# A change to a kernel

A Trainium2 kernel in raw Bass. Each change is traced through the code before it is run; then its result is given, and at the end why.

## The inputs

From the reference program:

~~~python
kernel_name = 'mk_recurrent_d4_jaxref_r8_c3e849'
~~~

The reference program's inputs, by name, type and shape:

~~~text
L0_attn_hidden_states: float32 [16, 256, 128]
L0_attn_alpha: float32 [1, 1, 128]
L0_attn_fc_w: float32 [128, 128]
L0_attn_fc_b: float32 [128]
L0_attn_fc_r_w: float32 [128, 128]
L0_attn_fc_r_b: float32 [128]
L0_attn_fc_i_w: float32 [128, 128]
L0_attn_fc_i_b: float32 [128]
L0_attn_fc_gate_w: float32 [128, 128]
L0_attn_fc_gate_b: float32 [128]
L0_attn_norm_w: float32 [128]
L0_attn_norm2_w: float32 [128]
L0_attn_mlp_gate_w: float32 [384, 128]
L0_attn_mlp_gate_b: float32 [384]
L0_attn_mlp_fc_w: float32 [384, 128]
L0_attn_mlp_fc_b: float32 [384]
L0_attn_out_w: float32 [128, 384]
L0_attn_out_b: float32 [128]
L0_ffn_wqkv: float32 [2, 128, 1536]
L0_ffn_q_scale: float32 [2, 64]
L0_ffn_k_scale: float32 [2, 64]
L0_ffn_wo: float32 [2, 512, 128]
L0_ffn_ln_g: float32 [2, 128]
L0_ffn_ln_b: float32 [2, 128]
L0_ffn_w1: float32 [2, 128, 682]
L0_ffn_b1: float32 [2, 682]
L0_ffn_w2: float32 [2, 341, 128]
L0_ffn_b2: float32 [2, 128]
L1_attn_w_attn: float32 [384, 128]
L1_attn_w_proj: float32 [128, 128]
L1_ffn_Wg: float32 [128, 8]
L1_ffn_bg: float32 [8]
L1_ffn_W1: float32 [8, 128, 512]
L1_ffn_b1: float32 [8, 512]
L1_ffn_W2: float32 [8, 512, 128]
L1_ffn_b2: float32 [8, 128]
L2_attn_Wqa: float32 [128, 64]
L2_attn_Wqb: float32 [64, 128]
L2_attn_Wkva: float32 [128, 32]
L2_attn_Wkvb: float32 [32, 64]
L2_attn_Wout: float32 [128, 128]
L2_attn_bout: float32 [128]
L2_ffn_W1: float32 [512, 128]
L2_ffn_b1: float32 [512]
L2_ffn_W2: float32 [128, 512]
L2_ffn_b2: float32 [128]
L3_attn_W_kv: float32 [128, 32]
L3_attn_g_kv: float32 [32]
L3_attn_W_kdec: float32 [32, 128]
L3_attn_W_vdec: float32 [32, 128]
L3_attn_W_q: float32 [128, 64]
L3_attn_W_qdec: float32 [64, 128]
L3_attn_W_krope: float32 [128, 512]
L3_attn_W_qrope: float32 [64, 512]
L3_attn_W_o: float32 [128, 128]
L3_ffn_w_freq_real: float32 [128, 128]
L3_ffn_w_freq_imag: float32 [128, 128]
L3_ffn_bias: float32 [128]
~~~

## The kernel

This version passes the check below. Parts that the changes do not touch are left out, as marked.

~~~python
from contextlib import ExitStack
import numpy as np
import concourse.bass as bass
from concourse import mybir
ALU = mybir.AluOpType
ACT = mybir.ActivationFunctionType
AX = mybir.AxisListType
F32 = mybir.dt.float32
BF16 = mybir.dt.bfloat16
I32, U32 = mybir.dt.int32, mybir.dt.uint32
P = 128
B, L = 16, 256
N = B * L
TILE = 512
NT = N // TILE
# ... lines 16 to 24 stand in the diff
FCH = [(0, 128), (128, 128), (256, 128)]
NEXP, EH = 8, 512
BIG = -1e30
CREDIT = 3
def const_cast():
    i = np.arange(P)
    ident = np.eye(P)
# ... lines 32 to 40 left out
    parts = [("ident", ident), ("causal_q", causal), ("causal_k", causal.T), ("local_q0", local_q0),
# ... lines 42 to 49 left out
def const_local_rope():
    half = np.arange(0, D64, 2, dtype=np.float32)
# ... lines 52 to 54 left out
    base = (half.astype(np.float64) + 0.4 * D64) / (1.4 * D64)
# ... lines 56 to 78 left out
def const_alibi():
# ... lines 80 to 88 left out
    rows = np.stack([hi, mid, lo]).reshape(3, -1)
    ones = np.ones_like(rows)
    return np.concatenate([ones, -rows], 0), np.concatenate([rows, ones], 0)
def widths(parts):
    at, where = 0, {}
    for name, n in parts:
        where[name] = (at, n)
        at += n
    return where, at
CAST = widths([(n, a.shape[1]) for n, a in const_cast()])
CONF = widths([(n, a.shape[1]) for n, a in const_f32()])
DH = [d * 1 + h * D8 for d in range(D8) for h in range(H16)]
W_L0A = widths([("fc", P), ("fr", P), ("fi", P), ("gate", P), ("mg", 3 * P), ("mf", 3 * P), ("mo", 3 * P), ("fc_b", 1),
                ("fr_b", 1), ("fi_b", 1), ("gate_b", 1), ("norm", 1), ("norm2", 1), ("alpha", 1), ("mo_b", 1),
                ("mg_b", 3), ("mf_b", 3)])
W_L0F = widths([("wq", 512), ("wk", 512), ("wv", 512), ("wo", 512), ("w1", 2 * HID),
# ... lines 105 to 112 stand in the diff
W_L3 = widths([("wkv", 32), ("gkv", 1), ("kd", P), ("vd", P), ("qT", P), ("qd", P), ("qr", 512), ("kr", 512), ("wo", P),
               ("cos", 4 * L), ("sin", 4 * L), ("dc", P), ("ds", P), ("dsn", P), ("dcm", P), ("dsm", P), ("fr", P),
               ("fi", P), ("fb", 1)])
def pack(tile, where):
    def part(name, lo=0, n=None, rows=P):
        at, width = where[name]
        n = width - lo if n is None else n
        return tile[0:rows, at + lo:at + lo + n]
    return part
class Core:
    pass
def at_least(eng, sem, value):
    if isinstance(value, int) and value <= 0:
        return
    eng.wait_ge(sem, value)
# ... lines 128 to 131 left out
        for lag, stage in stages:
            if 0 <= i - lag < NT:
                stage(i - lag)
def layer_norm(k, call, src, dst, shift=False, affine=None, gate=None):
    nc, s = k.nc, k.s
    base = call * NT
    cols = lambda t: slice(t * TILE, (t + 1) * TILE)
    with ExitStack() as ctx:
# ... lines 140 to 142 left out
        hs = ctx.enter_context(nc.sbuf_tensor(f"ln_hs{call}", [P, U, TILE], F32)) if shift else None
        block = ctx.enter_context(nc.Block())
        if shift or gate is not None:
            @block.gpsimd
            def _(pool):
                if shift:
                    rows = hs[64:128, :, :].rearrange("p u (b l) -> p (u b) l", l=L)
                    nc.gpsimd.memset(rows[:, :, 0:1], 0.0).then_inc(s.ln_zero, 1)
                    pool.wait_ge(s.ln_zero, k.shifts + 1)
                for t in range(NT):
                    if shift:
                        pool.wait_ge(s.ln_free, base + t + 1)
# ... lines 155 to 160 left out
        def _(pe):
            def centre(t):
                pe.wait_ge(s.ln_free, base + t + 1)
# ... lines 164 to 171 left out
            def variance(t):
                pe.wait_ge(s.ln_squared, base + t + 1)
# ... lines 174 to 177 left out
        def _(act):
# ... lines 179 to 181 left out
            def square(t):
                act.wait_ge(s.ln_centred, base + t + 1)
                nc.scalar.activation(sq[:, t % U, :], k.ps[:, t % U, :], ACT.Square).then_inc(s.ln_squared, 1)
            def rsqrt(t):
                act.wait_ge(s.ln_var, base + t + 1)
                nc.scalar.activation(rs[:, t % U, :], k.ps[:, U + t % U, :], ACT.Abs_reciprocal_sqrt, bias=k.eps5[:, 0:1]
                                     ).then_inc(s.ln_rstd, 1)
            def square_root(t):
                act.wait_ge(s.ln_rstd, base + t + 1)
# ... lines 191 to 193 left out
        def _(dve):
# ... lines 195 to 201 left out
            def shifted(t):
                if shift:
                    dve.wait_ge(s.ln_free, base + t + 1)
# ... lines 205 to 207 left out
            def exact(t):
                u = t % U
                dve.wait_ge(s.ln_rstd2, base + t + 1)
                nc.vector.scalar_tensor_tensor(out=y2[:, u, :], in0=k.ps[:, U + u, :], scalar=1e-5, in1=y2[:, u, :],
                                               op0=ALU.add, op1=ALU.mult).then_inc(s.ln_vy2, 1)
                dve.wait_ge(s.ln_vy2, base + t + 1)
                nc.vector.scalar_tensor_tensor(out=rs[:, u, :], in0=y2[:, u, :], scalar=-3.0, in1=rs[:, u, :],
                                               op0=ALU.add, op1=ALU.mult).then_inc(s.ln_exact, 1)
                dve.wait_ge(s.ln_exact, base + t + 1)
                nc.vector.scalar_tensor_tensor(out=dst[:, cols(t)], in0=rs[:, u, :], scalar=-0.5, in1=k.ps[:, u, :],
                                               op0=ALU.mult, op1=ALU.mult).then_inc(s.ln_free, 1)
                if affine:
                    dve.wait_ge(s.ln_free, base + U + t + 1)
# ... lines 221 to 225 left out
def rms_norm(k, call, src, dst, weight, rows=P, mean="mean", before=None):
    nc, s = k.nc, k.s
    base = call * NT
    cols = lambda t: slice(t * TILE, (t + 1) * TILE)
    with ExitStack() as ctx:
# ... lines 231 to 234 left out
        block = ctx.enter_context(nc.Block())
        x = lambda t: k.ps[0:rows, t % U, :] if before else src[:, cols(t)]
        @block.tensor
        def _(pe):
            def product(t):
                if before:
                    pe.wait_ge(s.rms_free, base + t + 1)
                    nc.tensor.matmul(k.ps[0:rows, t % U, :], before[0], before[1][:, cols(t)], start=True, stop=True
                                     ).then_inc(s.rms_product, 1)
            def square_mean(t):
                pe.wait_ge(s.rms_squared, base + t + 1)
                nc.tensor.matmul(k.ps[0:rows, U + t % U, :], k.cf(mean, rows=rows, n=rows), sq[0:rows, t % U, :],
                                 start=True, stop=True).then_inc(s.rms_mean, 1)
            norm_steps(pe, (0, product), (1, square_mean))
        @block.scalar
        def _(act):
            def square(t):
                act.wait_ge(s.rms_free, base + t + 1)
                if before:
                    act.wait_ge(s.rms_product, t + 1)
                nc.scalar.activation(sq[0:rows, t % U, :], x(t), ACT.Square).then_inc(s.rms_squared, 1)
            def rsqrt(t):
                act.wait_ge(s.rms_mean, base + t + 1)
                nc.scalar.activation(rs[0:rows, t % U, :], k.ps[0:rows, U + t % U, :], ACT.Abs_reciprocal_sqrt,
                                     bias=k.eps6[0:rows, 0:1]).then_inc(s.rms_rstd, 1)
            def square_root(t):
                act.wait_ge(s.rms_rstd, base + t + 1)
                nc.scalar.activation(y2[0:rows, t % U, :], rs[0:rows, t % U, :], ACT.Square).then_inc(s.rms_rstd2, 1)
            norm_steps(act, (0, square), (2, rsqrt), (2, square_root))
        @block.vector
        def _(dve):
            nc.vector.tensor_scalar(wh[0:rows, :], weight, -0.5, None, ALU.mult).then_inc(s.rms_weight, 1)
            dve.wait_ge(s.rms_weight, call + 1)
            def exact(t):
                u = t % U
                dve.wait_ge(s.rms_rstd2, base + t + 1)
                nc.vector.scalar_tensor_tensor(out=y2[0:rows, u, :], in0=k.ps[0:rows, U + u, :], scalar=1e-6,
                                               in1=y2[0:rows, u, :], op0=ALU.add, op1=ALU.mult).then_inc(s.rms_vy2, 1)
# ... lines 273 to 282 left out
    base = call * NT
# ... lines 284 to 287 left out
        block = ctx.enter_context(nc.Block())
# ... lines 289 to 360 left out
def recurrent_mixer(k, w, work):
    nc, s = k.nc, k.s
    XN, S, Y = k.XN, k.S, k.Y
# ... lines 364 to 367 left out
    sp = outer.enter_context(nc.sbuf_tensor("mix_sp", [P, 6], F32))
    with ExitStack() as ctx:
        ig = ctx.enter_context(nc.sbuf_tensor("mix_i", [P, 2, TILE], F32))
        block = ctx.enter_context(nc.Block())
        @block.tensor
        def _(pe):
            with pe.Fori(0, NT // 2) as turn:
                i = turn * 2
                for u in range(2):
                    pe.wait_ge(s.mix_used, i + u + 1)
                    for n, name in enumerate(("fr", "fi", "fc")):
                        nc.tensor.matmul(k.ps[:, 2 * n + u, :], w(name), Hb[:, tok(i + u)], start=True, stop=True
                                         ).then_inc(s.mix_product, 1)
        @block.scalar
        def _(act):
            nc.scalar.activation(sp[:, 0:1], w("alpha"), ACT.Abs).then_inc(s.sp_step, 1)
            act.wait_ge(s.sp_step, 1)
            nc.scalar.activation(sp[:, 1:2], sp[:, 0:1], ACT.Exp, scale=-1.0).then_inc(s.sp_step, 1)
            act.wait_ge(s.sp_step, 2)
            nc.scalar.activation(sp[:, 2:3], sp[:, 1:2], ACT.Ln, bias=k.cf("ones", n=1)).then_inc(s.sp_step, 1)
            with act.Fori(0, NT // 2) as turn:
                i = turn * 2
                for u in range(2):
                    act.wait_ge(s.mix_product, 3 * (i + u) + 2)
                    nc.scalar.activation(R[:, tok(i + u)], k.ps[:, u, :], ACT.Sigmoid, bias=w("fr_b"))
                    nc.scalar.activation(ig[:, u, :], k.ps[:, 2 + u, :], ACT.Sigmoid, bias=w("fi_b")
                                         ).then_inc(s.mix_sigmoid, 1)
# ... lines 395 to 412 left out
        block = ctx.enter_context(nc.Block())
        @block.tensor
        def _(pe):
            for t in range(NT):
                nc.tensor.matmul(k.ps[:, t, :], w("gate"), Hb[:, t * TILE:(t + 1) * TILE], start=True, stop=True
                                 ).then_inc(s.gate_product, 1)
        @block.scalar
        def _(act):
            act.wait_ge(s.sp_coef, 1)
            for c in range(NC):
                cols = slice(c * 2 * TILE, (c + 1) * 2 * TILE)
                nc.scalar.activation(R[:, cols], R[:, cols], ACT.Exp, scale=sp[:, 4:5]).then_inc(s.decay, 1)
            for c in range(NC):
                act.wait_ge(s.decay2, c + 1)
                nc.scalar.activation(a2[:, c, :], a2[:, c, :], ACT.Sqrt, scale=-1.0, bias=k.cf("ones", n=1)
                                     ).then_inc(s.keep, 1)
            for t in range(NT):
                act.wait_ge(s.gate_product, t + 1)
                nc.scalar.activation(GT[:, t * TILE:(t + 1) * TILE], k.ps[:, t, :], ACT.Gelu, bias=w("gate_b")
                                     ).then_inc(s.gate_ready, 1)
        @block.gpsimd
        def _(pool):
            for c in range(NC):
                cols = slice(c * 2 * TILE, (c + 1) * 2 * TILE)
                pool.wait_ge(s.decay, c + 1)
                nc.gpsimd.tensor_tensor(a2[:, c, :], R[:, cols], R[:, cols], ALU.mult).then_inc(s.decay2, 1)
            for t in range(NT):
                cols = slice(t * TILE, (t + 1) * TILE)
                pool.wait_ge(s.gated, t + 1)
                nc.gpsimd.tensor_tensor(Uv[:, cols], Uv[:, cols], XN[:, cols], ALU.add).then_inc(s.hs2, 1)
# ... lines 443 to 475 left out
def live(i, lag):
    return not isinstance(i, int) or 0 <= i - lag < B
# ... lines 478 to 480 left out
LA_VALUE_LAG, LA_RING = 1, 2
LA_SCALED_FIRST = 2
LA_MAX_AT = 6
POOL_SCALED = [(1, 0, 0), (1, 1, 1), (1, 2, 0), (1, 3, 1), (0, 0, 0), (0, 1, 1)]
def local_attention(k, layer, w, rope, X0, Yd):
    nc, s, ps = k.nc, k.s, k.ps
    row0 = layer * B
# ... lines 488 to 490 left out
    with ExitStack() as ctx:
        sb = lambda n, shape, dt=F32: ctx.enter_context(nc.sbuf_tensor(f"la{layer}_{n}", shape, dt))
# ... lines 493 to 508 left out
        pr = sb("pr", [P, LA_RING, 320])
# ... lines 510 to 512 left out
        block = ctx.enter_context(nc.Block())
# ... lines 514 to 562 left out
        def _(pe):
# ... lines 564 to 593 left out
                nc.tensor.matmul(ps[:, 4, 0:128], k.cb("ident"), k.cb("local_q0"), start=False, stop=True)
                nc.tensor.matmul(ps[:, 4, 128:320], q[:, 128:256], kk[:, 64:256], start=True, stop=False)
                nc.tensor.matmul(ps[:, 4, 128:320], k.cb("ident"), k.cb("local_q1"), start=False, stop=True
                                 ).then_inc(s.la_score, 1)
# ... lines 598 to 605 left out
                nc.tensor.matmul(ps[:, 5, 0:192], k.cb("ident"), k.cb("local_k0"), start=False, stop=False)
                nc.tensor.matmul(ps[:, 5, 0:192], sel, mT[:, n, 0:192], start=False, stop=True)
                nc.tensor.matmul(ps[:, 5, 192:320], kk[:, 128:256], q[:, 128:256], start=True, stop=False)
                nc.tensor.matmul(ps[:, 5, 192:320], k.cb("ident"), k.cb("local_k0", 0, P), start=False, stop=False)
# ... lines 610 to 629 left out
                    nc.tensor.matmul(ps[:, 2 + q, :], hs[:, n, q * P:(q + 1) * P], w("wv"), start=True, stop=True
                                     ).then_inc(s.la_vprod, 1)
            def turn(i, half):
# ... lines 633 to 637 left out
                for c in range(2):
                    for q in range(2):
                        at = c * L + q * P
# ... lines 641 to 645 left out
                    m = nc.tensor.matmul(ps[:, 6, 0:L], w("wo", c * P, P), oT[:, c, :], start=(c == 0), stop=(c == 3))
# ... lines 647 to 654 left out
            def step(i, n):
                for x in range(H8):
                    if live(i, 0) and x in LA_PRODUCTS:
                        product(i, n, LA_PRODUCTS[x])
                    row = 1 if x >= LA_MAX_AT else 2
# ... lines 660 to 665 left out
                    row = 3 if x >= LA_VALUE_LAG else 4
# ... lines 667 to 722 left out
        def _(dve):
# ... lines 724 to 751 left out
            def step(i, n):
                b = row0 + i
                for x in range(H8):
# ... lines 755 to 767 left out
                    row = 1 if x >= LA_MAX_AT else 2
# ... lines 769 to 792 left out
                    if live(i, 1) and x in (2, 3):
                        half = own[:LA_SCALED_FIRST] if x == 2 else own[LA_SCALED_FIRST:]
# ... lines 795 to 804 left out
            rows_pipeline(dve, step, 4, NS)
# ... lines 806 to 811 stand in the diff
        sb = lambda n, shape, dt=F32: ctx.enter_context(nc.sbuf_tensor(f"at{call}_{n}", shape, dt))
        a = Core()
        a.value_from = value_from
        a.row0, a.rd0, a.slots = row0, rd0, slots
        a.value_row = 1 if slots > 2 else 2
        xv = sb("xv", [a.value_from[0], slots, L])
        a.Qs = sb("qs", [P, slots, H16 * L], stack_dt)
        a.Ks = sb("ks", [P, slots, H16 * L], stack_dt)
        V = sb("v", [P, slots, 2, 2, 8 * GW + GW])
        nm = sb("nm", [P, 2, H16])
# ... lines 822 to 828 stand in the diff
        def heads(n, q, parity, half):
            lo = 4 * GW * parity + GW // 2 * half
# ... lines 831 to 837 left out
        block = ctx.enter_context(nc.Block())
# ... lines 839 to 873 left out
        def _(pool):
            nc.gpsimd.memset(a.Ks[:], 0.0).then_inc(s.at_zeroed, 1)
# ... lines 876 to 882 left out
            m.then_inc(s.at_init, 1)
# ... lines 884 to 892 stand in the diff
                            r = slice(32 * g, 32 * g + 32)
# ... lines 894 to 904 left out
        def _(pe):
# ... lines 906 to 939 left out
                nc.tensor.matmul(o[:, 0:128], k.cb("ident"), k.cb("causal_q"), start=False, stop=True)
                nc.tensor.matmul(o[:, 128:384], q[:, 128:256], kk[:, 0:256], start=True, stop=False)
                nc.tensor.matmul(o[:, 256:384], k.cb("ident"), k.cb("causal_q"), start=False, stop=True
                                 ).then_inc(s.at_score, 1)
            def keyed(i, n, h):
                u = H16 * (row0 + i) + h
                if h == 0:
                    pe.wait_ge(s.at_mt, row0 + i + 1)
                at_least(pe, s.at_prob, u - 1)
                q, kk = a.Qs[:, n, h * L:(h + 1) * L], a.Ks[:, n, h * L:(h + 1) * L]
# ... lines 950 to 962 stand in the diff
                    pe.wait_ge(s.at_vread, row0 + i + 1)
# ... lines 964 to 970 stand in the diff
            def step(i, n):
                for x in range(H16):
                    if live(i, 0) and x % ROUND == 0 and x // ROUND < rounds:
                        product(i, n, x // ROUND)
                    if live(i, 3) and x == 1:
# ... lines 976 to 982 stand in the diff
                    if live(i, a.value_row) and x == 7:
# ... lines 984 to 988 left out
        def _(act):
            a.act_init(act)
# ... lines 991 to 1009 stand in the diff
                    if live(i, 3) and x == 1:
                        act.wait_ge(s.at_shift, b - 2)
# ... lines 1012 to 1018 stand in the diff
                            m = nc.scalar.copy(sums[32 * g:32 * g + 32, :], raw[r:r + 32, g % 2 * L:(g % 2 + 1) * L])
# ... lines 1020 to 1033 left out
        def _(dve):
            nc.vector.memset(a.Qs[:], 0.0).then_inc(s.at_zeroed, 1)
            def step(i, n):
                b = row0 + i
                for x in range(H16):
                    if live(i, 2):
                        dve.wait_ge(s.at_score, H16 * (b - 2) + x + 1)
                        if x == 0:
                            at_least(dve, s.at_m2, 3 * (b - 2))
                        nc.vector.tensor_reduce(nm[:, 0, x:x + 1], ps[:, 2 + x % 2, 0:128], AX.X, ALU.max, negate=True)
                        nc.vector.tensor_reduce(nm[:, 1, x:x + 1], ps[:, 2 + x % 2, 128:384], AX.X, ALU.max,
# ... lines 1045 to 1051 stand in the diff
                        dve.wait_ge(s.at_out, b - 3)
                        to = k.S[:, bass.ds((i - 4) * L, L)]
# ... lines 1054 to 1060 left out
                if live(i, 2):
                    c = 3 * (b - 2)
                    dve.wait_ge(s.at_max, H16 * (b - 1))
# ... lines 1064 to 1066 left out
                    nc.vector.tensor_copy(m2[:, :, 0:H16], nb[:]).then_inc(s.at_m2, 1)
# ... lines 1068 to 1071 left out
def split_stacks(k, a, sb, name):
    nc, s = k.nc, k.s
    a.parts = sb("parts", [P, 3, 2 * L], BF16)
# ... lines 1075 to 1087 left out
    def leading(act, i, src):
        at_least(act, s.at_scratch, 32 * (a.row0 + i))
        nc.scalar.copy(a.parts[:, 0, :], src).then_inc(s.at_hi, 1)
# ... lines 1091 to 1094 left out
    def middle(act, i):
        act.wait_ge(s.at_res, a.row0 + i + 1)
        nc.scalar.copy(a.parts[:, 1, :], a.res[:]).then_inc(s.at_mid, 1)
    def last(pool, i):
        pool.wait_ge(s.at_mid, a.row0 + i + 1)
        nc.gpsimd.tensor_tensor(a.parts[:, 2, :], a.res[:], a.parts[:, 1, :], ALU.subtract).then_inc(s.at_parts, 1)
    a.leading, a.rest, a.middle, a.last = leading, rest, middle, last
def alibi_attention(k, w, alibi):
    nc, s, ps = k.nc, k.s, k.ps
    def make(a, sb):
        split_stacks(k, a, sb, "alibi")
        half = H16 * L // 2
        rows16 = sb("alibi", [P, half], BF16)
        parts = [(j, c, slice(32 * j + 64 * c, 32 * j + 64 * c + 6)) for j in range(2) for c in range(2)]
        a.pool_round = lambda pool, i, n, x: a.last(pool, i) if x == 6 else None
        def load(sp):
            for j, c, r in parts:
                sp.dma_start(k.Y[r, 0:half], alibi[j][:, c * half:(c + 1) * half]).then_inc(s.alibi_loaded, 16)
# ... lines 1113 to 1122 stand in the diff
            nc.scalar.copy(rows16[:], k.Y[:, 0:half]).then_inc(s.alibi_cast, 1)
        a.act_init = cast
        def product(i, n, r):
            nc.tensor.matmul(ps[:, 0, 0:L], w("wq"), k.XN[:, bass.ds(i * L, L)], start=True, stop=True)
            return nc.tensor.matmul(ps[:, 0, L:2 * L], w("wk"), k.XN[:, bass.ds(i * L, L)], start=True, stop=True)
# ... lines 1128 to 1143 left out
    nc, s, ps = k.nc, k.s, k.ps
# ... lines 1145 to 1179 left out
def latent_attention(k, w, fold, kvn):
    nc, s, ps = k.nc, k.s, k.ps
    def make(a, sb):
        ta, tb = sb("ta", [P, 2, 2 * L]), sb("tb", [P, 2, 2 * L])
        qk = sb("parts", [P, 2, 5, L])
# ... lines 1185 to 1230 left out
        def pool_round(pool, i, n, x):
            p = x // ROUND
            if x % ROUND == 2 and 1 <= p < 5:
# ... lines 1234 to 1236 left out
                    at_least(pool, s.at_scratch, 32 * (a.row0 + i))
                nc.gpsimd.tensor_tensor(qk[:, (p - 1) // 2, 1 + c:4 + c:2, :], ta[:, e, :].rearrange("p (a t) -> p a t", a=2),
# ... lines 1239 to 1245 stand in the diff
    XN = k.XN
    tokens = k.Y
    sorted_in = nc.dram_tensor("experts_in", (XT * P, P), F32).ap()
    sorted_out = nc.dram_tensor("experts_out", (XT * P, P), F32).ap()
    by_tile = lambda dram, lo, hi: dram[lo * P:hi * P, :].rearrange("(t p) d -> p t d", p=P)
    with ExitStack() as ctx:
# ... lines 1252 to 1257 stand in the diff
        gs = sb("gs", [P, NCH, NEXP])
        best = sb("best", [P, NCH])
        pick = sb("pick", [P, NCH])
        at = sb("at", [P, NCH, NEXP])
        hot = sb("hot", [P, NCH, NEXP])
# ... lines 1263 to 1280 left out
        hr = sb("hr", [P, 2, EH])
        hT = sb("ht", [P, 2, EH])
# ... lines 1283 to 1291 stand in the diff
                nc.gpsimd.iota(count_i[:], [[1, XT]], base=0, channel_multiplier=0).then_inc(s.moe_iota, 1)
                for e in range(NEXP):
# ... lines 1294 to 1304 left out
                                                 tokens[:, c * P:(c + 1) * P], None).then_inc(s.moe_scattered, 16)
                pool.wait_ge(s.moe_scattered, 16 * NCH)
# ... lines 1307 to 1313 stand in the diff
                    m = nc.tensor.transpose(ps[:, 0, c * NEXP:(c + 1) * NEXP], scores[:, c * P:(c + 1) * P],
                                            k.cf("identf", n=NEXP, rows=NEXP))
# ... lines 1316 to 1327 left out
                nc.tensor.matmul(ps[:, 0, n:2 * n], k.cf("before"), flat, start=True, stop=True
                                 ).then_inc(s.moe_prefix, 1)
            @block.scalar
            def _(act):
# ... lines 1332 to 1338 stand in the diff
            @block.vector
            def _(dve):
                n = NCH * NEXP
# ... lines 1342 to 1404 left out
            def _(sp):
                for j in range(2):
                    sp.dma_start(xs[:, cuts[j]:cuts[j + 1], :], by_tile(sorted_in, cuts[j], cuts[j + 1])
                                 ).then_inc(s.moe_sorted, 16)
                    sp.wait_ge(s.moe_sorted, 16 * (j + 1))
                for lo, hi in ((0, XT - 6), (XT - 6, XT)):
                    sp.wait_ge(s.moe_stored, hi)
                    sp.dma_start(by_tile(sorted_out, lo, hi), ys[:, lo:hi, :]).then_inc(s.moe_kept, 16)
                sp.wait_ge(s.moe_kept, 32)
            @block.gpsimd
            def _(pool):
                def step(i, n):
                    if has(i, 0):
                        if isinstance(i, int):
                            pool.wait_ge(s.moe_sorted, 16 if i < first else 32)
                        at_least(pool, s.moe_turned, i - 1)
                        nc.gpsimd.tensor_copy(xin[:, n, :], xs[:, bass.ds(i, 1), :].rearrange("p t d -> p (t d)")
                                              ).then_inc(s.moe_fetched, 1)
                    if isinstance(i, int) and i == first - 1:
                        pool.wait_ge(s.moe_sorted, 32)
                tile_pipeline(pool, step)
# ... lines 1426 to 1434 left out
                        nc.tensor.matmul(ps[:, 2 + m, :], xT[:, m, :], w("w1")[:, bass.ds(e1 * EH, EH)], start=True, stop=True
                                         ).then_inc(s.moe_hidden, 1)
# ... lines 1437 to 1462 left out
            def _(act):
                def step(i, n):
                    if has(i, 2):
                        t = i - 2
                        act.wait_ge(s.moe_turn, t + 1)
                        at_least(act, s.moe_out, t - 1)
                        nc.scalar.activation(hT[:, n, :], ps[:, 4 + n, :], ACT.Relu).then_inc(s.moe_relu, 1)
                    if has(i, 0):
                        act.wait_ge(s.moe_turned, i + 1)
                        at_least(act, s.moe_hidden, i - 1)
                        nc.scalar.copy(xT[:, n, :], ps[:, n, 0:P]).then_inc(s.moe_features, 1)
                tile_pipeline(act, step)
# ... lines 1475 to 1495 left out
            def _(pool):
                for c in range(NCH):
                    g = c // GR
                    gathered = (s.moe_gathered0, s.moe_gathered1)[g % 2]
                    if c % GR == 0:
                        at_least(pool, gathered, 16 * GR * (g // 2))
                    nc.gpsimd.indirect_dma_start(xs[:, c, :], None, sorted_out,
                                                 bass.IndirectOffsetOnAxis(place_i[:, c:c + 1], 0)).then_inc(gathered, 16)
            @block.tensor
            def _(pe):
                for t in range(NT):
                    g = 4 * t // GR
                    pe.wait_ge((s.moe_gathered0, s.moe_gathered1)[g % 2], 16 * GR * (g // 2 + 1))
                    for q in range(4):
                        m = nc.tensor.transpose(ps[:, t, q * P:(q + 1) * P], xs[:, 4 * t + q, :], k.cf("identf"))
                    m.then_inc(s.moe_back, 1)
            @block.scalar
            def _(act):
                for t in range(NT):
                    act.wait_ge(s.moe_back, NT + t + 1)
                    nc.scalar.copy(k.Y[:, t * TILE:(t + 1) * TILE], ps[:, t, :])
def ternary(k, call, wt):
    nc, s, ps = k.nc, k.s, k.ps
    n = 512
    with ExitStack() as ctx:
# ... lines 1521 to 1523 left out
        hi = ctx.enter_context(nc.sbuf_tensor(f"tern_hi{call}", [P, n], F32))
        block = ctx.enter_context(nc.Block())
        @block.vector
        def _(dve):
            base = 8 * call
# ... lines 1529 to 1544 left out
        def _(pe):
            pe.wait_ge(s.tern, 8 * call + 1)
            nc.tensor.matmul(ps[:, 0, 0:1], k.cf("mean"), part[:, 0:1], start=True, stop=True).then_inc(s.tern_mean, 1)
def fold_products(k, sem, jobs):
    nc, ps = k.nc, k.ps
# ... lines 1550 to 1553 left out
        def _(pe):
            for j, (out, pairs) in enumerate(jobs):
                m, n = out.shape[0], out.shape[-1]
                for e, (a, b) in enumerate(pairs):
                    mm = nc.tensor.matmul(ps[0:m, j, 0:n], a, b, start=(e == 0), stop=(e == len(pairs) - 1))
                mm.then_inc(k.s.fold, 1)
        @block.vector
        def _(dve):
            for j, (out, pairs) in enumerate(jobs):
                m, n = out.shape[0], out.shape[-1]
                dve.wait_ge(k.s.fold, done + j + 1)
                nc.vector.tensor_copy(out, ps[0:m, j, 0:n]).then_inc(k.s.folded, 1)
def gated_linear(k, call, weight, bias, src, out):
    nc, s, ps = k.nc, k.s, k.ps
    base = call * NT
    cols = lambda t: slice(t * TILE, (t + 1) * TILE)
    with nc.Block() as block:
        @block.tensor
        def _(pe):
            for t in range(NT):
                nc.tensor.matmul(ps[:, t, :], weight, src[:, cols(t)], start=True, stop=True).then_inc(s.lin_product, 1)
        @block.scalar
        def _(act):
            for t in range(NT):
                act.wait_ge(s.lin_product, t + 1)
                nc.scalar.activation(k.Y[:, cols(t)], ps[:, t, :], ACT.Silu, bias=bias).then_inc(s.silu, 1)
        @block.vector
        def _(dve):
            for t in range(NT):
                dve.wait_ge(s.silu, base + t + 1)
                nc.vector.tensor_tensor(k.Y[:, cols(t)], k.S[:, cols(t)], k.Y[:, cols(t)], ALU.mult).then_inc(s.gate_times, 1)
                dve.wait_ge(s.gate_times, base + t + 1)
                nc.vector.tensor_tensor(k.X[:, cols(t)], k.X[:, cols(t)], k.Y[:, cols(t)], ALU.add).then_inc(s.gate_added, 1)
        @block.sync
        def _(sp):
            for t in range(NT):
                sp.wait_ge(s.gate_added, base + t + 1)
                sp.dma_start(out[:, cols(t)], k.X[:, cols(t)]).then_inc(s.out_stored, 16)
            sp.wait_ge(s.out_stored, 16 * NT)
class Signals:
    def __init__(self, new):
# ... lines 1595 to 1599 left out
        self.load_moe = new("load_moe")
# ... lines 1601 to 1690 left out
        self.at_score = new("at_score")
        self.at_m2 = new("at_m2")
# ... lines 1693 to 1698 stand in the diff
        self.at_raw = new("at_raw")
        self.at_zeroed = new("at_zeroed")
# ... lines 1701 to 1710 left out
        self.alibi_rows = new("alibi_rows")
# ... lines 1712 to 1715 left out
        self.moe_scored = new("moe_scored")
# ... lines 1717 to 1748 left out
def program(nc, x, cast, conf, rope0, alibi_q, alibi_k, l0a, l0f0, l0f1, l1, moe, moeb, l2, l3, out, stop=99):
    with ExitStack() as ctx:
# ... lines 1751 to 1753 left out
        sb = lambda n, shape, dt=F32: ctx.enter_context(nc.sbuf_tensor(n, shape, dt))
        k.X, k.XN, k.S, k.Y = (sb(n, [P, N]) for n in ("x", "xn", "s", "y"))
# ... lines 1756 to 1758 left out
        k.cb, k.cf = pack(castt, CAST[0]), pack(conft, CONF[0])
        k.ps = ctx.enter_context(nc.psum_tensor("ps", [P, 8, TILE], F32))
# ... lines 1761 to 1765 left out
                def _(sp):
                    sp.dma_start(out, buf[:]).then_inc(s.out_stored, 16)
                    sp.wait_ge(s.out_stored, 16)
        stack = ExitStack()
        with stack:
            new = lambda n, shape, dt=F32: stack.enter_context(nc.sbuf_tensor(n, shape, dt))
            f0, f1, r0 = new("w_l0f0", [P, W_L0F[1]]), new("w_l0f1", [P, W_L0F[1]]), new("w_l0t", [P, W_L0T[1]])
            with nc.sbuf_tensor("w_l0a", [P, W_L0A[1]], F32) as a0:
                with nc.Block() as block:
                    @block.sync
                    def _(sp):
                        sp.dma_start(conft[:], conf).then_inc(s.load_const, 16)
                        for t in range(4):
                            cols = slice(t * N // 4, (t + 1) * N // 4)
                            sp.dma_start(k.X[:, cols], x[:, cols]).then_inc(s.load_x, 16)
                        sp.dma_start(raw, cast).then_inc(s.load_const, 16)
                        sp.dma_start(a0[:], l0a).then_inc(s.load_l0a, 16)
                        sp.dma_start(r0[:], rope0).then_inc(s.load_l0f, 16)
                        sp.dma_start(f0[:], l0f0).then_inc(s.load_l0f, 16)
                        sp.dma_start(f1[:], l0f1).then_inc(s.load_l0f, 16)
                        sp.wait_ge(s.load_x, 64)
                    @block.vector
                    def _(dve):
                        nc.vector.memset(k.eps5[:], 1e-5).then_inc(s.credit, 1)
                        nc.vector.memset(k.eps6[:], 1e-6).then_inc(s.credit, 1)
                        nc.vector.sem_inc(s.ln_free, U)
                        nc.vector.sem_inc(s.rms_free, U)
                        nc.vector.sem_inc(s.ff_gelu, CREDIT)
                        nc.vector.sem_inc(s.ff_value_used, CREDIT)
                        nc.vector.sem_inc(s.ff_hid_used, CREDIT)
                        nc.vector.sem_inc(s.ff_out_used, 2)
                        nc.vector.sem_inc(s.mix_used, 2)
                        dve.wait_ge(s.load_const, 32)
                        nc.vector.tensor_copy(castt[:], raw).then_inc(s.cast, 1)
# ... lines 1800 to 1805 left out
                    def _(sp):
                        sp.wait_ge(s.load_l0a, 16)
# ... lines 1808 to 1815 left out
                def _(sp):
                    sp.wait_ge(s.load_l0f, 48)
            hid = k.XN
            for layer, t in enumerate((f0, f1)):
# ... lines 1820 to 1825 left out
                feed_forward(k, 1 + layer, NT * 3 * (1 + layer), hid, HCH,
                             lambda lo, n: w("w1", HID + lo, n), lambda c, n: w("b1g", c, 1, rows=n),
                             lambda lo, n: w("w1", lo, n), lambda c, n: w("b1a", c, 1, rows=n),
                             lambda c, n: w("w2", c * P, P, rows=n), w("b2"), k.Y, k.Y)
                if stop == 4 + 2 * layer:
# ... lines 1831 to 1852 stand in the diff
            t2 = inner.enter_context(nc.sbuf_tensor("w_l2", [P, W_L2[1]], F32))
            fold = inner.enter_context(nc.sbuf_tensor("l2_fold", [P, 5, P], F32))
            w2 = pack(t2, W_L2[0])
            with nc.Block() as block:
                @block.sync
                def _(sp):
                    sp.dma_start(t2[:], l2).then_inc(s.load_l2, 16)
                    sp.wait_ge(s.load_l2, 16)
# ... lines 1861 to 1880 left out
                def _(sp):
                    sp.dma_start(t3[:], l3).then_inc(s.load_l3, 16)
                    sp.wait_ge(s.load_l3, 16)
# ... lines 1884 to 1897 left out
def lay(where, **parts):
    packed = np.zeros((P, where[1]), np.float32)
    for name, a in parts.items():
        at, n = where[0][name]
        a = np.asarray(a)
        a = a.reshape(a.shape[0], -1)
        assert a.shape[1] == n, (name, a.shape, n)
        packed[:a.shape[0], at:at + n] = a
    return packed
def chunked(a, rows=P):
# ... lines 1908 to 1910 left out
def padded(a, sizes):
    out, at = [], 0
# ... lines 1913 to 1916 left out
def kernel(**inputs):
# ... lines 1918 to 1921 left out
    packs = {}
# ... lines 1923 to 1928 left out
    col = lambda x: x.reshape(-1, 1)
# ... lines 1930 to 1938 left out
    for l in range(2):
        wq, wk, wv = np.split(a["wqkv"][l], 3, 1)
        b1 = a["b1"][l].reshape(-1, 1)
        packs[f"l0f{l}"] = lay(W_L0F, wq=wq[:, halves], wk=wk[:, halves], wv=wv, wo=chunked(a["wo"][l]),
                               w1=a["w1"][l], w2=padded(a["w2"][l], sizes), q1=four(a["q_scale"][l][:32]),
                               q2=four(a["q_scale"][l][32:]), k1=four(a["k_scale"][l][:32]), k2=four(a["k_scale"][l][32:]),
                               lg=col(a["ln_g"][l]), lb=col(a["ln_b"][l]), b1a=padded(b1[:HID], sizes),
# ... lines 1946 to 1954 stand in the diff
    a, f = g("L2_attn_"), g("L2_ffn_")
# ... lines 1956 to 1958 left out
    swap = [h * D8 + (d ^ 1) for d in range(D8) for h in range(H16)]
# ... lines 1960 to 1975 left out
~~~

## The check

Each version is built for the chip and then run in the instruction-level simulator with its race detector on. The run must end, and the outputs must be finite and agree with the reference within bounds. A version can fail by a data race, a semaphore race, a deadlock, NaN or inf, wrong values, a read of memory that it has not written, or a refusal by the build. The simulator fills memory that was never written with NaN and refuses most reads of bytes that still belong to an earlier tile.

## Change 1, to the kernel above

~~~diff
--- before.py
+++ after.py
@@ -16,9 +16,8 @@
 U = 4
 H16, D8 = 16, 8
 GW = 64
-KEY_LAG, VALUE_LAG = 4, 6
+LAGS, LAGS_WIDE = (4, 6, 4), (4, 6, 4)
 ROUND = 3
-RING = 4
 H8, D64 = 8, 64
 HID = 341
 HCH = [(0, 128), (128, 128), (256, HID - 256)]
@@ -105,8 +104,8 @@
                 ("w2", 3 * P), ("q1", 1), ("q2", 1), ("k1", 1), ("k2", 1), ("lg", 1), ("lb", 1), ("b1a", 3),
                 ("b1g", 3), ("b2", 1)])
 W_L0T = widths([("qc", L), ("qs", L), ("kc", L), ("ks", L)])
-W_L1 = widths([("wq", P), ("wk", P), ("wv", P), ("wo", P)])
-W_MOE = widths([("wg", NEXP), ("bg", 1), ("w1", NEXP * EH), ("w2", NEXP * EH)])
+W_L1 = widths([("wq", P), ("wk", P), ("wv", P), ("wo", P), ("wg", NEXP), ("bg", 1)])
+W_MOE = widths([("w1", NEXP * EH), ("w2", NEXP * EH)])
 W_MOEB = widths([("b1", NEXP * EH), ("b2", NEXP * P)])
 W_L2 = widths([("qaT", P), ("qb", P), ("qbr", P), ("kvaT", P), ("kb", P), ("kbr", P), ("vb", P), ("wo", P), ("bo", 1),
                ("cos", L), ("sin", L), ("f1", 512), ("f1b", 4), ("f2", 512), ("f2b", 1)])
@@ -806,6 +805,7 @@
 def attention(k, call, slots, stack_dt, scale, rounds, value_from, value_w, out_w, out_b, make):
     nc, s, ps = k.nc, k.s, k.ps
     row0 = call * B
+    key_lag, value_lag, ring = LAGS if slots > 2 else LAGS_WIDE
     rd0 = k.rounds
     sd0 = k.stack_dmas
     with ExitStack() as ctx:
@@ -822,7 +822,7 @@
         nb = sb("nb", [P, 2, H16], BF16)
         m2 = sb("m2", [P, 2, P])
         mT = sb("mt", [P, slots, L], BF16)
-        pr = sb("pr", [P, RING, 384])
+        pr = sb("pr", [P, ring, 384])
         raw = sb("raw", [P, 2 * L])
         sums = sb("sums", [P, L])
         oT = sb("oT", [P, L])
@@ -884,9 +884,18 @@
             def step(i, n):
                 b = row0 + i
                 for x in range(H16):
+                    row = 3 + (x < key_lag)
+                    if live(i, row):
+                        h = (x - key_lag) % H16
+                        u = H16 * (b - row) + h
+                        pool.wait_ge(s.at_prob, u + 1)
+                        pool.nop(nofuse=True)
+                        diagonal = pr[:, h % ring, :].rearrange("p (c t) -> p c t", c=3)[:, 0:3:2, :]
+                        nc.gpsimd.affine_select(out=diagonal, in_=diagonal, pattern=[[0, 2], [1, P]], compare_op=ALU.is_ge,
+                                                fill=0.0, base=0, channel_multiplier=-1).then_inc(s.at_masked, 1)
                     if live(i, 0):
                         a.pool_round(pool, i, n, x)
-                    if live(i, 4) and x == VALUE_LAG + 4:
+                    if live(i, 4) and x == value_lag + 4:
                         pool.wait_ge(s.at_rec, b - 3)
                         at_least(pool, s.at_out, b - 4)
                         for g in range(4):
@@ -950,13 +959,11 @@
                 o = ps[:, 4 + h % 2, :]
                 sel = k.cb("sel", h * P, P)
                 nc.tensor.matmul(o[:, 0:256], kk[:, 0:128], q[:, 0:256], start=True, stop=False)
-                nc.tensor.matmul(o[:, 0:128], k.cb("ident"), k.cb("causal_k"), start=False, stop=False)
                 nc.tensor.matmul(o[:, 0:256], sel, mT[:, n, 0:256], start=False, stop=True)
                 nc.tensor.matmul(o[:, 256:384], kk[:, 128:256], q[:, 128:256], start=True, stop=False)
-                nc.tensor.matmul(o[:, 256:384], k.cb("ident"), k.cb("causal_k"), start=False, stop=False)
                 nc.tensor.matmul(o[:, 256:384], sel, mT[:, n, 128:256], start=False, stop=True).then_inc(s.at_keyed, 1)
             def values(i, n, h):
-                pe.wait_ge(s.at_prob, H16 * (row0 + i) + h + 1)
+                pe.wait_ge(s.at_masked, H16 * (row0 + i) + h + 1)
                 if h % 8 == 0:
                     at_least(pe, s.at_raw, 2 * (row0 + i) - 1 + h // 8)
                 if h == 0:
@@ -964,7 +971,7 @@
                 g, j = h // 4, h % 4
                 lo, row = 4 * GW * (g % 2) + GW * j, GW * (g // 2)
                 o = ps[row:row + GW, 7, g % 2 * L:(g % 2 + 1) * L]
-                w = pr[:, h % RING, :]
+                w = pr[:, h % ring, :]
                 nc.tensor.matmul(o, V[:, n, 0, g // 2, lo:lo + GW], w[:, 0:L], start=(j == 0), stop=False)
                 nc.tensor.matmul(o[:, P:L], V[:, n, 1, g // 2, lo:lo + GW], w[:, L:L + P], start=False, stop=(j == 3)
                                  ).then_inc(s.at_attended, 1)
@@ -976,7 +983,7 @@
                         shifts(i)
                     if live(i, 2):
                         maxima(i - 2, (n - 2) % slots, x)
-                    for stage, lag in ((keyed, KEY_LAG), (values, VALUE_LAG)):
+                    for stage, lag in ((keyed, key_lag), (values, value_lag)):
                         row = 3 + (x < lag)
                         if live(i, row):
                             stage(i - row, (n - row) % slots, (x - lag) % H16)
@@ -991,19 +998,19 @@
             def step(i, n):
                 b = row0 + i
                 for x in range(H16):
-                    for half, at, row in ((0, VALUE_LAG + 8, 3), (1, VALUE_LAG, 4)):
+                    for half, at, row in ((0, value_lag + 8, 3), (1, value_lag, 4)):
                         if live(i, row) and x == at:
                             act.wait_ge(s.at_attended, H16 * (b - row) + 8 * (half + 1))
                             at_least(act, s.at_divided, 4 * (b - row))
                             r = slice(64 * half, 64 * half + 64)
                             nc.scalar.copy(raw[r, :], ps[r, 7, :]).then_inc(s.at_raw, 1)
-                    row = 3 + (x < KEY_LAG)
+                    row = 3 + (x < key_lag)
                     if live(i, row):
-                        h = (x - KEY_LAG) % H16
+                        h = (x - key_lag) % H16
                         u = H16 * (b - row) + h
                         act.wait_ge(s.at_keyed, u + 1)
-                        at_least(act, s.at_attended, u - RING + 1)
-                        nc.scalar.activation(pr[:, h % RING, :], ps[:, 4 + h % 2, 0:384], ACT.Exp, scale=scale
+                        at_least(act, s.at_attended, u - ring + 1)
+                        nc.scalar.activation(pr[:, h % ring, :], ps[:, 4 + h % 2, 0:384], ACT.Exp, scale=scale
                                              ).then_inc(s.at_prob, 1)
                     if live(i, 0):
                         a.act_round(act, i, n, x)
@@ -1012,7 +1019,7 @@
                         if live(i, 3 + slots):
                             at_least(act, s.at_keyed, H16 * (b - 2 - slots))
                         nc.scalar.copy(mT[:, (n - 3) % slots, :], ps[:, 1, 0:L]).then_inc(s.at_mt, 1)
-                    if live(i, 4) and x == VALUE_LAG + 1:
+                    if live(i, 4) and x == value_lag + 1:
                         act.wait_ge(s.at_raw, 2 * (b - 3))
                         for g in range(4):
                             r = g // 2 * GW + GW // 2 * (1 - g % 2)
@@ -1045,7 +1052,7 @@
                                                 negate=True).then_inc(s.at_max, 1)
                     if live(i, 0):
                         a.vector_round(dve, i, n, x)
-                    if live(i, 4) and x == VALUE_LAG + 3:
+                    if live(i, 4) and x == value_lag + 3:
                         dve.wait_ge(s.at_sums, b - 3)
                         nc.vector.reciprocal(sums[:], sums[:]).then_inc(s.at_rec, 1)
                     if live(i, 4) and x == 15:
@@ -1113,10 +1120,10 @@
         a.load_constant_rows = load
         def fill(sp):
             sp.wait_ge(s.alibi_cast, 1)
-            for n in range(a.slots):
-                for j, c, r in parts:
-                    sp.dma_start((a.Qs, a.Ks)[j][48:54, n, c * half:(c + 1) * half], rows16[r, :]).then_inc(s.alibi_rows, 16)
-            sp.wait_ge(s.alibi_rows, 64 * a.slots)
+            for j, c, r in parts:
+                sp.dma_start((a.Qs, a.Ks)[j][48:54, :, c * half:(c + 1) * half],
+                             rows16[r, :].unsqueeze(1).to_broadcast([6, a.slots, half])).then_inc(s.alibi_rows, 16)
+            sp.wait_ge(s.alibi_rows, 64)
         a.fill_constant_rows = fill
         def cast(act):
             act.wait_ge(s.alibi_loaded, 64)
@@ -1239,7 +1246,7 @@
                                         tb[:, e, :].rearrange("p (a t) -> p a t", a=2), ALU.add).then_inc(s.at_sum, 1)
         a.pool_round = pool_round
     attention(k, 2, 2, F32, float(40.0 ** -0.5), 5, (32, kvn), w("vd", rows=32), w("wo"), None, make)
-def experts(k, w, both):
+def experts(k, wgate, weights, both):
     nc, s, ps = k.nc, k.s, k.ps
     NCH = N // P
     XT = NCH + NEXP - 1
@@ -1252,6 +1259,8 @@
         sb = lambda n, shape, dt=F32: ctx.enter_context(nc.sbuf_tensor(f"moe_{n}", shape, dt))
         bias = sb("bias", [P, W_MOEB[1]])
         wb = pack(bias, W_MOEB[0])
+        both_w = sb("weights", [P, W_MOE[1]])
+        w = pack(both_w, W_MOE[0])
         xs = sb("xs", [P, XT, P])
         ys = sb("ys", [P, XT, P])
         scores = sb("scores", [NEXP, N])
@@ -1283,9 +1292,10 @@
         with nc.Block() as block:
             @block.sync
             def _(sp):
-                sp.dma_start(bias[:], both).then_inc(s.load_moe, 16)
                 sp.wait_ge(s.moe_init, 2)
                 sp.dma_start(by_tile(sorted_in, 0, XT), ys[:]).then_inc(s.moe_cleared, 16)
+                sp.dma_start(both_w[:], weights).then_inc(s.load_moe, 16)
+                sp.dma_start(bias[:], both).then_inc(s.load_moe, 16)
                 sp.wait_ge(s.load_moe, 32)
             @block.gpsimd
             def _(pool):
@@ -1307,7 +1317,7 @@
             @block.tensor
             def _(pe):
                 for t in range(NT):
-                    nc.tensor.matmul(ps[0:NEXP, t, :], w("wg"), XN[:, t * TILE:(t + 1) * TILE], start=True, stop=True
+                    nc.tensor.matmul(ps[0:NEXP, t, :], wgate("wg"), XN[:, t * TILE:(t + 1) * TILE], start=True, stop=True
                                      ).then_inc(s.moe_gate, 1)
                 pe.wait_ge(s.moe_scored, NT)
                 for c in range(NCH):
@@ -1332,7 +1342,7 @@
                 for t in range(NT):
                     act.wait_ge(s.moe_gate, t + 1)
                     nc.scalar.activation(scores[:, t * TILE:(t + 1) * TILE], ps[0:NEXP, t, :], ACT.Identity,
-                                         bias=w("bg", rows=NEXP)).then_inc(s.moe_scored, 1)
+                                         bias=wgate("bg", rows=NEXP)).then_inc(s.moe_scored, 1)
                 for t in range(NT):
                     act.wait_ge(s.moe_back, t + 1)
                     nc.scalar.copy(tokens[:, t * TILE:(t + 1) * TILE], ps[:, 1 + t % 7, :]).then_inc(s.moe_tokens, 1)
@@ -1693,6 +1703,7 @@
         self.at_shift = new("at_shift")
         self.at_mt = new("at_mt")
         self.at_prob = new("at_prob")
+        self.at_masked = new("at_masked")
         self.at_divided = new("at_divided")
         self.at_attended = new("at_attended")
         self.at_sums = new("at_sums")
@@ -1831,22 +1842,16 @@
                     return dump(k.Y)
         with ExitStack() as inner:
             t1 = inner.enter_context(nc.sbuf_tensor("w_l1", [P, W_L1[1]], F32))
-            tm = inner.enter_context(nc.sbuf_tensor("w_moe", [P, W_MOE[1]], F32))
             with nc.Block() as block:
                 @block.sync
                 def _(sp):
                     sp.dma_start(t1[:], l1).then_inc(s.load_l1, 16)
-                    sp.dma_start(tm[:], moe).then_inc(s.load_moe, 16)
                     sp.wait_ge(s.load_l1, 16)
             layer_norm(k, 3, k.X, k.XN, gate=0)
             alibi_attention(k, pack(t1, W_L1[0]), (alibi_q, alibi_k))
             if stop == 8:
                 return dump(k.S)
-            with nc.Block() as block:
-                @block.sync
-                def _(sp):
-                    sp.wait_ge(s.load_moe, 16)
-            experts(k, pack(tm, W_MOE[0]), moeb)
+            experts(k, pack(t1, W_L1[0]), moe, moeb)
             if stop == 9:
                 return dump(k.Y)
         with ExitStack() as inner:
@@ -1946,9 +1951,10 @@
                                b1g=padded(b1[HID:], sizes), b2=col(a["b2"][l]))
     a = g("L1_attn_")
     wq, wk, wv = np.split(a["w_attn"], 3, 0)
-    packs["l1"] = lay(W_L1, wq=wq.T[:, DH], wk=wk.T[:, DH], wv=wv.T, wo=a["w_proj"].T)
-    a = g("L1_ffn_")
-    packs["moe"] = lay(W_MOE, wg=a["Wg"], bg=col(a["bg"]), w1=a["W1"].transpose(1, 0, 2),
+    f = g("L1_ffn_")
+    packs["l1"] = lay(W_L1, wq=wq.T[:, DH], wk=wk.T[:, DH], wv=wv.T, wo=a["w_proj"].T, wg=f["Wg"], bg=col(f["bg"]))
+    a = f
+    packs["moe"] = lay(W_MOE, w1=a["W1"].transpose(1, 0, 2),
                        w2=chunked(a["W2"].reshape(-1, P)))
     on_all = lambda x: np.broadcast_to(x.reshape(1, -1), (P, x.size))
     packs["moeb"] = lay(W_MOEB, b1=on_all(a["b1"]), b2=on_all(a["b2"]))
~~~

### Trace

1. Hunks in order.
   - Lag and ring constants become tuples. Both are `(4, 6, 4)`, so `key_lag`, `value_lag`, `ring` keep 4, 6, 4 and `pr` keeps its size.
   - `wg` and `bg` move from `W_MOE` to `W_L1`.
   - Pool gains a wait on `at_prob`, a nop and an `affine_select` on `pr`, incrementing the new `at_masked`.
   - `keyed` loses its two `causal_k` matmuls (banks 4 and 5). `values` waits on `at_masked` instead of `at_prob`.
   - The ALiBi fill becomes four broadcast DMAs, with a count of 64.
   - `experts` takes `wgate` and `weights`, allocates `moe_weights`, and loads it in its first block.
   - Host packing follows the move.

2. Is the mask geometry right? In `keyed`, `kk` is the stationary operand, so a partition is a key and a column is a query. Columns 0:128 are keys 0..127 by queries 0..127. Columns 128:256 are the same keys by queries 128..255, all allowed. Columns 256:384 are keys 128..255 by queries 128..255. The view `c=3`, `[:, 0:3:2, :]` takes chunks 0 and 2. The kept condition is `0*c + t - p >= 0`, meaning query >= key. The selection agrees with the causal rule, and the operand is SBUF on GpSimd, which needs no PSUM port.

3. Ordering on `pr`. For call 0, i=3, x=4: row=3, h=0, b=3, u=0, and Pool waits `at_prob >= 1`. Then `at_masked` becomes 1, and `values(0, n, 0)` at x=6 waits for `16*0+0+1 = 1`. For a middle trip, i=8, x=2: row=4, h=14, u=16*4+14=78, Pool waits for 79, and `values` for h=14 at x=4 of i=8 waits for 79. Last, i=19, x=3: row=4, h=15, u=255, wait 256. Later calls continue by `row0`. The ACT rewrite of slot `h % 4` waits `at_attended >= u-3`, and that attended product itself followed `at_masked` for head u-4. ACT write, Pool rewrite, PE reads and the next ACT write form one chain.

4. Could Pool's new wait close a cycle? At turn x the mask needs `at_prob`, hence `keyed` at turn x. PE reaches that after `values` of turn x-1, which needs the mask of turn x-3. Pool's later wait `at_rec` at x=10 needs DVE at x=9, ACT sums at x=7, the raw copy at x=6, and `values` of h=15 at x=5, whose mask is at x=3. Pool's `a.last` at x=6 waits for `at_mid`, which comes from ACT's `middle`. The turn of ACT's `middle` is left out. Every printed dependency goes to an equal or earlier turn, with no return edge.

5. PSUM accumulation without the mask. On columns 0:256 the score matmul has `start=True` and the `sel` matmul has `stop=True`. Columns 256:384 then open a new group in the same bank. The PSUM page of the Trainium skill says `first_mm` clears bits over the whole bank but not data; the first group is already finished, so its sums survive. No accumulation is lost.

6. What reaches the exponential now? Previously the mask made forbidden cells hugely negative before `ACT.Exp`. Now they are exponentiated raw and discarded afterwards. The maximum subtracted through `sel` and `mT` is still causal, because `maxima` retains `causal_q`. A forbidden score may therefore exceed the subtracted maximum. How far?

7. The ALiBi rows are `[ones, -rows]` for queries and `[rows, ones]` for keys, so their product is linear, slope times (key minus query), with no absolute value or clamp. For key 127 and query 0 the term is +127 times the slope. The only causal key of query 0 is key 0, so the exponent is about 127*slope plus a content difference. The slope formula is in left-out lines. The customary first slope for sixteen heads is 2**-0.5 = 0.7071, giving 89.8. The fp32 exponential overflows above about 88.72. Keys 126 and 127 against query 0 (89.1 and 89.8), and key 127 against query 1 (89.1), lie over the line; so do their counterparts in chunk 2, where earlier causal keys raise the maximum only through content. With content noise across sixteen batch rows, an overflow somewhere is very likely.

8. Does the infinity escape? `pr` holds it in fp32 until `affine_select` replaces the cell with `fill=0.0`. `values` waits on `at_masked`, so the PE sees zero there. If the select discards its input, the output stays finite. The infinity nevertheless exists on the way, as an ACT result and a Pool input. The Trainium skill does not say how an intermediate infinity is treated by the simulator.

9. ALiBi fill. The destination `[48:54, :, c*half:...]` is `[6, slots, half]`; the source `[6, half]` is unsqueezed and broadcast to the same shape. Both are bf16, so no cast. Four DMAs at 16 give 64, and the wait is for the full total. The destination names each element once; the DMA page of the Trainium skill allows a source to repeat.

10. Experts. `moe_weights` is 2*8*512 fp32 = 32768 bytes, replacing an outer tile of 32804 bytes; `t1` grows 36 bytes. The sum inside experts is unchanged, and attention has more room. `load_moe` receives 16+16 in this block and sync waits for 32 before it ends. The removed block waited for 16 of the old load; this replaces it. `w("w1")` is read in a later block. `wgate("wg")` and `wgate("bg")` read `t1`, loaded under `load_l1 >= 16`. `lay` writes both from `f`, and `a = f` keeps `W1`, `W2`, `b1`, `b2` correct.

11. Weighing. Synchronisation, space and packing close. The riskiest alteration is the unmasked exponential on ALiBi cells: the printed rows let it run away linearly, and overflow is expected with ordinary slopes. `fill=0.0` should hide it from the outputs, so a pass remains open if only outputs are judged. The forecast is an infinity caught on the way, with moderate confidence.

Verdict before the run: it produces NaN or inf (chance of passing: 45 in 100).

### Result

The version produced NaN or inf.

~~~text
NonfiniteError: dt.float32@ps_set+2048:[[4096, 128], [1, 384]]_acted has 74 nonfinite elements, 0.15055338541666669%
~~~

## Why change 1 failed

Another version passed the same check. Against the failing version:

~~~diff
--- before.py
+++ after.py
@@ -884,15 +884,6 @@
             def step(i, n):
                 b = row0 + i
                 for x in range(H16):
-                    row = 3 + (x < key_lag)
-                    if live(i, row):
-                        h = (x - key_lag) % H16
-                        u = H16 * (b - row) + h
-                        pool.wait_ge(s.at_prob, u + 1)
-                        pool.nop(nofuse=True)
-                        diagonal = pr[:, h % ring, :].rearrange("p (c t) -> p c t", c=3)[:, 0:3:2, :]
-                        nc.gpsimd.affine_select(out=diagonal, in_=diagonal, pattern=[[0, 2], [1, P]], compare_op=ALU.is_ge,
-                                                fill=0.0, base=0, channel_multiplier=-1).then_inc(s.at_masked, 1)
                     if live(i, 0):
                         a.pool_round(pool, i, n, x)
                     if live(i, 4) and x == value_lag + 4:
@@ -959,11 +950,13 @@
                 o = ps[:, 4 + h % 2, :]
                 sel = k.cb("sel", h * P, P)
                 nc.tensor.matmul(o[:, 0:256], kk[:, 0:128], q[:, 0:256], start=True, stop=False)
+                nc.tensor.matmul(o[:, 0:128], k.cb("ident"), k.cb("causal_k"), start=False, stop=False)
                 nc.tensor.matmul(o[:, 0:256], sel, mT[:, n, 0:256], start=False, stop=True)
                 nc.tensor.matmul(o[:, 256:384], kk[:, 128:256], q[:, 128:256], start=True, stop=False)
+                nc.tensor.matmul(o[:, 256:384], k.cb("ident"), k.cb("causal_k"), start=False, stop=False)
                 nc.tensor.matmul(o[:, 256:384], sel, mT[:, n, 128:256], start=False, stop=True).then_inc(s.at_keyed, 1)
             def values(i, n, h):
-                pe.wait_ge(s.at_masked, H16 * (row0 + i) + h + 1)
+                pe.wait_ge(s.at_prob, H16 * (row0 + i) + h + 1)
                 if h % 8 == 0:
                     at_least(pe, s.at_raw, 2 * (row0 + i) - 1 + h // 8)
                 if h == 0:
@@ -1703,7 +1696,6 @@
         self.at_shift = new("at_shift")
         self.at_mt = new("at_mt")
         self.at_prob = new("at_prob")
-        self.at_masked = new("at_masked")
         self.at_divided = new("at_divided")
         self.at_attended = new("at_attended")
         self.at_sums = new("at_sums")
~~~

The repair restores both `k.cb("causal_k")` matmuls in `keyed`. Without them, scores of keys later than the query reach `nc.scalar.activation(pr[:, h % ring, :], ps[:, 4 + h % 2, 0:384], ACT.Exp, scale=scale` unmasked. The value subtracted through `sel` and `mT` is a maximum over causal keys only, so a later key's score can lie far above it and the fp32 exponential gives inf. `affine_select` with `fill=0.0` runs only after `at_prob`.

The message fits this place. Offset 2048 in a row of 4096 is 4 × 512, so bank 4, an even head; the shape is 128 by 384, and 74/49152 is 0.15055%. It does not name the call. ALiBi is likely, since its rows `[ones, -rows]` and `[rows, ones]` add slope times (key minus query) with no clamp.

The rule comes from the message: a nonfinite activation result fails by itself, whatever replaces it later. Masking before the exponential cures the overflow; removing the Pool select and `at_masked` only undoes the replacement.

Whether a chip's output suffers is unclear (not run): `values` waits for `at_masked`, so a select that discards its input would leave finite sums.

The trace in hindsight. The forecast was right. Steps 6 and 7 decided it: raw forbidden scores, a causal-only maximum, a linear ALiBi term.

Step 7's slope of 0.7071 was a guess from left-out lines. Its ALiBi term alone puts three cells per diagonal chunk over 88.72, six in all; the message counts 74, so content scores or another slope or call must supply the rest.

The result settles step 8's doubt about the checker: an infinity on the way is enough. It leaves open what the select does with an infinity. The trace named no second fault.

To carry over. When a mask moves from before an exponential to after it, bound the masked cells' exponents against the maximum actually subtracted; a later zero fill does not stop the exponential itself from overflowing.
